# A change to a kernel

A Trainium2 kernel in raw Bass. Each change is traced through the code before it is run; then its result is given, and at the end why.

## The inputs

From the reference program:

~~~python
kernel_name = 'mk_vit_tower_cls_d1_tok_img768_r4_0d3323'
~~~

The reference program's inputs, by name, type and shape:

~~~text
x: float32 [16, 128, 128, 3]
cls_tok: float32 [1, 1, 192]
L0_tok_W: float32 [768, 192]
L0_tok_b: float32 [192]
L0_attn_w_qkv: float32 [192, 768]
L0_attn_temp: float32 [12, 1]
L0_attn_w_out: float32 [768, 192]
L0_attn_b_out: float32 [192]
L0_ffn_ln1_g: float32 [192]
L0_ffn_ln1_b: float32 [192]
L0_ffn_W1: float32 [768, 192]
L0_ffn_b1: float32 [768]
L0_ffn_ln2_g: float32 [768]
L0_ffn_ln2_b: float32 [768]
L0_ffn_W2: float32 [192, 768]
L0_ffn_b2: float32 [192]
L0_ffn_sparsity: float32 []
~~~

## The kernel

This version passes the check below. Parts that the changes do not touch are left out, as marked.

~~~python
from contextlib import ExitStack
import numpy as np
import concourse.bass as bass
from concourse import mybir
from concourse.alu_op_type import AluOpType as ALU
ACT = mybir.ActivationFunctionType
AX = mybir.AxisListType
F32 = mybir.dt.float32
BF16 = mybir.dt.bfloat16
I32 = mybir.dt.int32
F16 = mybir.dt.float16
U16 = mybir.dt.uint16
P = 128
BATCH = 16
PATCHES = 64
SEQ = PATCHES + 1
D = 192
HALF = D // 2
HID = 768
C = HID // P
HEADS = 12
IPT = P // PATCHES
TILES = BATCH // IPT
EPS = 1e-5
N_W = HID * D
WCOLS = N_W // P
HI_ROUNDS = 15
LO_ROUNDS = 16
ROUNDS = HI_ROUNDS + LO_ROUNDS
BIG = 3.0e38
LIFT = 2.0 ** 127
ROUND_MAGIC = 1.5 * 2.0 ** 23
KEYS = 2 * WCOLS
MCH = KEYS // P
ONES_CH = 11
ONES_COLS = ONES_CH * P
SIGN_COLS = KEYS - ONES_COLS
EARLY = 2
ATTN_PLAN = [(0, 1, 2, 3), (0, 2, 3), (0, 1, 2, 3), (0, 1, 2, 3), (0, 1, 2, 3), (0, 1)]
assert EARLY + TILES + sum(map(len, ATTN_PLAN)) == ROUNDS and len(ATTN_PLAN) == TILES - 2
LAST_ROUNDS = len(ATTN_PLAN) - 1
PROJECT_0 = 2
HCOLS = 4
CLS_WITH = 4
def head_row(h):
    c = h // 2
    return 32 * (c % 4) + 2 * (c // 4) + h % 2
def vit_block(nc, x_t, cls_tok, tok_w, rows3, w_qkv, temp_cols, w_out, ln1_gb, w1_flat, w1_t, b1,
              ln2_gb, w2_t, sparsity, head_cols, rows_ident, out):
    ctx = ExitStack()
    with ctx:
        def sb(name, shape, dt=F32):
            return ctx.enter_context(nc.sbuf_tensor(name, shape, dt))
        def pb(name, shape, dt=F32):
            return ctx.enter_context(nc.psum_tensor(name, shape, dt))
        def sem(name):
            return ctx.enter_context(nc.semaphore(name))
# ... lines 58 to 61 left out
        wqkv_sb = sb("wqkv_sb", [HALF, 2, HID])
        wout_sb = sb("wout_sb", [P, C, D])
        temp_rows_sb = sb("temp_rows_sb", [P, C, 32])
        ln1gb_sb = sb("ln1gb_sb", [HALF, 2, 2])
        ln2gb_sb = sb("ln2gb_sb", [P, 2, C])
        hcols_sb = sb("hcols_sb", [P, C, 32])
        tcols = sb("tcols", [P, C, 32])
        ri_sb = sb("ri_sb", [P, C + 1, P])
        hrows_sb = ri_sb[:, 0:C, :]
        ident = ri_sb[:, C, :]
        ones = sb("ones", [P, P])
        ones_bf = sb("ones_bf", [P, P], BF16)
        filler = sb("filler", [P, 512], BF16)
# ... lines 75 to 91 left out
        invm = sb("invm", [P, 12, 32])
        nmx = sb("nmx", [P, 2])
        ex = sb("ex", [P, 2, SEQ])
        sm = sb("sm", [P, 2])
        rsm = sb("rsm", [P, 2])
        pi = sb("pi", [P, 2, SEQ + 1])
        sp = sb("sp", [P, 2])
        wp = sb("wp", [P, 2, 2, 6, SEQ])
        wwp = sb("wwp", [P, 2, 6, SEQ])
        ds = sb("ds", [P, 12])
        inv_sum = sb("inv_sum", [P, 12])
        att = sb("att", [P, 3, 12])
        oT = sb("oT", [P, 2, C, P])
# ... lines 105 to 127 left out
        gl = sb("gl", [P, 2, C, P + BATCH])
        glsq = sb("glsq", [P, 2, C, P + BATCH])
        b1_rest = glsq[0:1, :, :, :].rearrange("p i c n -> p (i c n)")[:, 0:HID]
        b1_parts = gl[0:1, :, :, :].rearrange("p i c n -> p (i c n)").bitcast(BF16)[:, 0:3 * HID]\
            .rearrange("p (j n) -> p j n", n=HID)
        gsum = sb("gsum", [P, 2, P + BATCH])
        mom = sb("mom", [P, 2, 2])
        ms = sb("ms", [P, 2, 4])
        fin = sb("fin", [P, 2, D])
        w2f_sb = sb("w2f_sb", [P, C, D])
        flat = sb("flat", [P, KEYS])
        absw = sb("absw", [P, KEYS])
        hi16 = sb("hi16", [P, KEYS], U16)
        lo16 = sb("lo16", [P, KEYS], U16)
        wide = sb("wide", [P, KEYS])
        cmask = sb("cmask", [P, KEYS], BF16)
# ... lines 144 to 159 left out
        ps_w = pb("ps_w", [P, 2, 512])
        ps_b = pb("ps_b", [P, 2, 512])
        ps_l = pb("ps_l", [P, 512])
        ps_o = pb("ps_o", [P, 512])
        ps_t = pb("ps_t", [P, 512])
        ps_c = pb("ps_c", [P, 512])
        cnt_part = ps_c[:, 0:2]
        cnt_all = ps_c[:, 4:6]
        cnt_own = ps_c[:, 4:5]
        asum_all = ps_c[:, 8:10]
        q_all = ps_c[:, 12:13]
        x_in = [sem(f"x_in{t}") for t in range(TILES)]
        tokw_in = sem("tokw_in")
        consts_in = sem("consts_in")
# ... lines 174 to 195 left out
        w_copied = sem("w_copied")
        wsq_ready = sem("wsq_ready")
        norm_step = sem("norm_step")
        invm_ready = sem("invm_ready")
        logits_done = sem("logits_done")
        tcols_ready = sem("tcols_ready")
        nmx_ready = sem("nmx_ready")
        rsm_ready = sem("rsm_ready")
        pi_scaled = sem("pi_scaled")
        exp_done = sem("exp_done")
        pi_ready = sem("pi_ready")
        spread_done = sem("spread_done")
        wp_ready = sem("wp_ready")
# ... lines 209 to 261 left out
        N_ATTN = 3
        N_FFN = 5
        CLS = TILES
        JOBS = [(t, 0, P) for t in range(TILES)]
        JOBS.insert(CLS_WITH + 1, (CLS, P, BATCH))
        NJ = len(JOBS)
# ... lines 268 to 271 left out
        def job(i):
            t, col, n = JOBS[i]
            return t, CLS_WITH if t == CLS else t, col, n, h1c[:] if t == CLS else h1[:, t, :]
        def last_job(t):
            return t + 2 if t >= CLS_WITH else t + 1
        def width(t):
            return P + BATCH if t == CLS_WITH else P
        def above(m, n=P):
            return sel[0:n, 10, m:m + 1]
        def below(m, n=P):
            return sel[0:n, 11, m:m + 1]
        def hid_half(i):
            return slice(i * HID // 2, (i + 1) * HID // 2)
        def stores_before(i, j):
            return sum(1 if t == CLS else IPT for t, _, _ in JOBS[i:j:2])
        @block.sync
        def _(sp):
# ... lines 289 to 310 left out
            for i, (t, _, n) in enumerate(JOBS):
                sp.wait_ge(fin_step, 2 * (i + 1))
                if t == CLS:
                    sp.dma_start(out[:, 0, :], fin[0:n, i % 2, :]).then_inc(stored[i % 2], 16)
                else:
                    for b in range(IPT):
                        sp.dma_start(out[IPT * t + b, 1:SEQ, :],
                                     fin[PATCHES * b:PATCHES * (b + 1), i % 2, :]).then_inc(stored[i % 2], 16)
            for i in range(2):
                sp.wait_ge(stored[i], 16 * stores_before(i, NJ))
        def turn_bank(f):
            return ps_t if f % 2 == 0 else ps_b[:, 0, :]
        def embed_bank(t):
            return (ps_o, ps_b[:, 1, :], ps_l)[t % 3]
        def ffn_turn_bank(j):
            return ps_c if j % 2 == 0 else ps_l
        def hidden_bank(j):
            return ps_w if j % 2 == 0 else ps_b
        def contract_bank(j):
            return ps_t if j % 2 == 0 else ps_o
        def cands(r):
            return r + 1 if r < HI_ROUNDS else r + 2
        def key_scale(r):
            return 2.0 ** (r - HI_ROUNDS if r < HI_ROUNDS else r - ROUNDS)
        @block.tensor
        def _(pe):
            def count(r, both=False):
                pe.wait_ge(mask_ready, r + 1)
                chunks = MCH if both else ONES_CH
                for k in range(chunks):
                    last = nc.tensor.matmul(cnt_part, cmask[:, k * P:(k + 1) * P], twos_bf[:, int(both), :],
                                            start=(k == 0), stop=(k == chunks - 1))
                last.then_inc(part_done, 1)
            def total(r, both=False):
                pe.wait_ge(part_copied, r + 1)
                if not both:
                    nc.tensor.matmul(cnt_own, to_own[:], part[:, 2:3], start=True, stop=False)
                    nc.tensor.matmul(cnt_own, to_first[:], part[:, 0:1], start=False, stop=False)
                    last = nc.tensor.matmul(cnt_own, to_second[:], part[:, 1:2], start=False, stop=True)
                else:
                    last = nc.tensor.matmul(cnt_all, ones_bf[:], part[:, 0:2], start=True, stop=True)
                last.then_inc(count_done, 1)
            def fill(bank, n):
                for _ in range(n):
                    nc.tensor.matmul(bank, filler[:, 0:P], filler[:], start=True, stop=True)
# ... lines 356 to 362 left out
                dst = embed_bank(t)[:, 0:D]
                for k in ks:
                    last = nc.tensor.matmul(dst, x_sb[:, t, k, :], tokw_sb[:, k, :],
                                            start=(k == 0), stop=(k == C - 1))
                if ks[-1] == C - 1:
                    last.then_inc(tok_done, 1)
            def turn_hn(f):
                n = BATCH if f == 0 else P
                pe.wait_ge(hn_ready, f + 1)
                if f >= 2:
                    pe.wait_ge(hT_ready, f - 1)
                for k in range(2):
                    last = nc.tensor.transpose(turn_bank(f)[0:HALF, k * P:k * P + n],
                                               hn[0:n, f % 2, k * HALF:(k + 1) * HALF], ident[0:n, 0:n])
                last.then_inc(hn_turned, 1)
            def project(t, cs):
                if cs[0] == 0:
                    pe.wait_ge(hT_ready, t + 2)
                    if t == 0:
                        pe.wait_ge(wqkv_in, 32)
                    else:
                        pe.wait_ge(w_copied, t)
                n = P + 1 if t == 0 else P
                at = t * P + (t > 0)
                for c in cs:
                    for k in range(2):
                        last = nc.tensor.matmul(ps_w[:, c // 3, (c % 3) * n:(c % 3 + 1) * n],
                                                wqkv_sb[:, k, c * P:(c + 1) * P], hT_all[:, k, at:at + n],
                                                start=(k == 0), stop=(k == 1))
                if cs[-1] == C - 1:
                    last.then_inc(w_done, 1)
            def logits(t):
                pe.wait_ge(invm_ready, t + 1)
                if t == 0:
                    pe.wait_ge(h0_ready, TILES - 2)
                else:
                    pe.wait_ge(exp_done, 2 * t)
                for b in range(IPT):
                    for c in range(C):
                        j = 2 * (c % 3) + b
                        g = 32 * (c % 4)
                        last = nc.tensor.matmul(ps_l[g:g + 32, b * SEQ:(b + 1) * SEQ],
                                                invm[:, (c // 3) * 6 + j, :], wsq[:, t % 2, c // 3, j, :],
                                                start=(c < 4), stop=(c + 4 >= C), tile_position=(0, g))
                last.then_inc(logits_done, 1)
            def spread(t, cs):
                if cs[0] == 0:
                    pe.wait_ge(pi_ready, t + 1)
                    if t == 0:
                        pe.wait_ge(h0_ready, TILES)
                        pe.wait_ge(hT_ready, TILES + 1)
                    else:
                        pe.wait_ge(inv_sum_ready, t)
                for c in cs:
                    last = nc.tensor.matmul(ps_b[:, c // 3, (c % 3) * 2 * (SEQ + 1):(c % 3 + 1) * 2 * (SEQ + 1)],
                                            hrows_sb[:, c, :], pi[:, :, :].rearrange("h b n -> h (b n)"),
                                            start=True, stop=True)
                if cs[-1] == C - 1:
                    last.then_inc(spread_done, 1)
            def combine(t, cs):
                if cs[0] == 0:
                    pe.wait_ge(oT_ready, t + 1)
# ... lines 425 to 433 left out
            def combine_cls():
                pe.wait_ge(ocls_ready, TILES)
                pe.wait_ge(h1_ready, TILES)
                for c in range(C):
                    last = nc.tensor.matmul(ps_o[0:BATCH, 0:D], ocls[:, c, :], wout_sb[:, c, :],
                                            start=(c == 0), stop=(c == C - 1))
                last.then_inc(out_done, 1)
            def beta_row():
                pe.wait_ge(tern_step, 3)
                pe.wait_ge(bet_ready, 1)
                for c in range(C):
                    nc.tensor.matmul(ps_t[:, 0:D], bet_b[:, c, :], w2q[:, c, :], start=(c == 0), stop=(c == C - 1))
            def column_sums():
                pe.wait_ge(w2g_ready, C)
                for c in range(C):
                    last = nc.tensor.matmul(ps_t[:, D:2 * D], ones[:], w2g[:, c, 0:D],
                                            start=(c == 0), stop=(c == C - 1))
                last.then_inc(rows_done, 1)
            def spread_next():
                pe.wait_ge(next_ready, 1)
                nc.tensor.transpose(ps_t[:, P:2 * P], s_own.to_broadcast([P, P]), ident)
                nc.tensor.transpose(ps_t[:, 0:P], sel[:, 0, 0:1].to_broadcast([P, P]), ident).then_inc(next_all, 1)
            def turn_yn(t):
                pe.wait_ge(yn_ready, t + 1)
# ... lines 458 to 498 left out
            def contract(i):
# ... lines 500 to 512 left out
                nc.tensor.matmul(dst[0:n, D + 1:D + 2], gsum[:, ht % 2, at:at + n], ones[:, 0:1],
                                 start=True, stop=True).then_inc(ffn_done, 1)
            pe.wait_ge(ones_set, 3)
            pe.wait_ge(filler_set, 1)
            pe.wait_ge(q_in, 16)
            nc.tensor.transpose(q_all, q_row[:].to_broadcast([1, P]), ones[0:1, 0:1]).then_inc(q_spread, 1)
            embed(0, range(C))
            fill(ps_w[:, 0, :], 4)
            for r in range(EARLY):
# ... lines 522 to 524 left out
                fill(ps_w[:, 0, :], 3)
            pe.wait_ge(consts_in, 16)
            for t in range(TILES):
                if 1 <= t < TILES - 1:
# ... lines 529 to 532 left out
                    project(0, range(2 * (t - PROJECT_0), 2 * (t - PROJECT_0) + 2))
                elif t == TILES - 1:
                    project(1, range(0, 4))
                count(EARLY + t)
                turn_hn(t)
                total(EARLY + t)
            logits(0)
            project(1, range(4, C))
            turn_hn(TILES)
            for s in range(TILES):
                rr = rounds_of.get(s, {})
                ahead = s + 1 < TILES
                if s == 1:
# ... lines 546 to 619 left out
        def _(act):
            act.dma_start(q_row[:], sparsity.partition_broadcast(1)).then_inc(q_in, 16)
            act.dma_start(tokw_sb[:], tok_w).then_inc(tokw_in, 16)
            for r in range(2):
                act.dma_start(flat[PATCHES:P, r * WCOLS:(r + 1) * WCOLS],
                              w2_t.rearrange("(p r) c n -> p r (c n)", r=2)[:, r, :]).then_inc(flat_in, 16)
            act.dma_start(ri_sb[:], rows_ident).then_inc(consts_in, 16)
            act.dma_start(temp_rows_sb[:], temp_cols.partition_broadcast(P)).then_inc(attn_in, 16)
            act.dma_start(hcols_sb[:], head_cols).then_inc(attn_in, 16)
            def signs_of(r):
                act.wait_ge(cand_ready, cands(r))
                if r == 0:
                    act.wait_ge(halves_ready, 1)
                keys = hi16 if r < HI_ROUNDS else lo16
                with nc.allow_low_precision(reason="whole numbers up to SIGN_COLS are exact in float16"):
                    nc.scalar.activation(signs[:], keys[:, ONES_COLS:], ACT.Sign, bias=cand[:], scale=-key_scale(r),
                                         accum_out=part[:, 2:3])
            def copy_part(r):
                act.wait_ge(part_done, r + 1)
                nc.scalar.copy(part[:, 0:2], cnt_part).then_inc(part_copied, 1)
            def copy_hT(f):
                act.wait_ge(hn_turned, f + 1)
                src = turn_bank(f)[0:HALF, 0:2 * P].rearrange("p (k n) -> p k n", k=2)
                if f == 0:
                    nc.scalar.copy(hT_all[:, :, P:P + 1], src[:, :, 0:1]).then_inc(hT_ready, 1)
                else:
                    at = (f - 1) * P + (f > 1)
                    nc.scalar.copy(hT_all[:, :, at:at + P], src).then_inc(hT_ready, 1)
            def w_parts(t):
                if t == 0:
                    for b in range(IPT):
                        src = ps_w[:, :, 0:3 * (P + 1)].rearrange("p k (c n) -> p k c n", n=P + 1)
                        yield (src[:, :, :, b * PATCHES:(b + 1) * PATCHES],
                               lambda buf, b=b: buf[:, 0].rearrange("p k (c b) n -> p k c b n", b=IPT)
                               [:, :, :, b, 0:PATCHES])
                else:
                    yield (ps_w[:, :, 0:3 * P].rearrange("p k (j n) -> p k j n", n=PATCHES),
                           lambda buf: buf[:, t % 2, :, :, 0:PATCHES])
            def square_w(t):
                act.wait_ge(w_done, t + 1)
                if t >= 2:
                    act.wait_ge(logits_done, t - 1)
                    act.wait_ge(wwp_ready, t - 1)
                for src, at in w_parts(t):
                    last = nc.scalar.activation(at(wsq), src, ACT.Square)
                last.then_inc(wsq_ready, 1)
            def copy_w(t):
                if t >= 2:
                    act.wait_ge(wp_ready, t - 1)
                for src, at in w_parts(t):
                    last = nc.scalar.copy(at(w_s), src)
                last.then_inc(w_copied, 1)
            def exps(t):
                act.wait_ge(nmx_ready, t + 1)
                for b in range(IPT):
                    nc.scalar.activation(ex[:, b, :], ps_l[:, b * SEQ:(b + 1) * SEQ], ACT.Exp, bias=nmx[:, b:b + 1],
                                         accum_out=sm[:, b:b + 1]).then_inc(exp_done, 1)
            def scale_pi(t):
                act.wait_ge(rsm_ready, t + 1)
                if t >= 1:
                    act.wait_ge(spread_done, t)
                for b in range(IPT):
                    nc.scalar.activation(pi[:, b, 0:SEQ], ex[:, b, :], ACT.Copy, scale=rsm[:, b:b + 1],
                                         accum_out=sp[:, b:b + 1]).then_inc(pi_scaled, 1)
            def spread_beta():
                act.wait_ge(gb_ready, 2)
                nc.scalar.copy(bet_b[:], gb2_s[:, 1, :].unsqueeze(2).to_broadcast([P, C, P])).then_inc(bet_ready, 1)
            def take_yT(t):
                n = width(t)
# ... lines 689 to 697 left out
                act.wait_ge(yT_ready, 2 * t + 2)
                nc.scalar.copy(y_parts[0:HALF, t % 2, 0, :, 0:n], yT[:, t % 2, :, 0:n]).then_inc(y_first, 1)
            def gelu(t):
                n = width(t)
# ... lines 702 to 711 left out
            def signs_w1(half):
                if half == 0:
                    act.wait_ge(ffn_in, 16 * N_FFN)
                    act.wait_ge(select_step, 13)
                cols = hid_half(half)
                for i, edge in enumerate((below, above)):
                    nc.scalar.activation(w1signs[:, i, :, cols], w1t_sb[:, :, cols], ACT.Sign, bias=edge(0, HALF))\
                        .then_inc(w_signed, 1)
            def signs_w2():
                for i, edge in enumerate((below, above)):
                    nc.scalar.activation(w2signs[:, i], w2f_sb[:], ACT.Sign, bias=edge(1)).then_inc(w_signed, 1)
            def gamma_w2():
                act.wait_ge(gb_ready, 2)
                act.wait_ge(tern_step, 3)
                for c in range(C):
                    nc.scalar.activation(w2g[:, c, 0:D], w2q[:, c, :], ACT.Copy, scale=gb2_s[:, 0, c:c + 1])\
                        .then_inc(w2g_ready, 1)
            def lift_hi(m):
                act.wait_ge(halves_ready, 1)
                cols = slice(m * WCOLS, (m + 1) * WCOLS)
                nc.scalar.activation(hi_value[:, cols], hi16[:, cols], ACT.Copy, scale=65536.0)\
                    .then_inc(hi_value_ready, 1)
            def magnitudes():
                nc.scalar.activation(absw[:], flat[:], ACT.Abs, accum_out=asum_own[:]).then_inc(abs_done, 1)
# ... lines 736 to 738 left out
                copy_part(r)
            for t in range(TILES):
                r = EARLY + t
                signs_of(r)
                copy_part(r)
                copy_hT(t)
                if t == 1:
                    act.wait_ge(flat_in, 64)
                    magnitudes()
                if t == PROJECT_0 + 2:
                    act.wait_ge(w_done, 1)
                    nc.scalar.copy(wcls[:], ps_w[:, :, 0:3 * (P + 1)].rearrange("p k (c n) -> p k c n", n=P + 1)
                                   [:, :, :, P]).then_inc(wcls_copied, 1)
# ... lines 752 to 795 left out
        def _(pool):
            def rstd_front(f):
                i = f % 2
                n = BATCH if f == 0 else P
                pool.wait_ge(st0_step, 2 * f + 2)
                if f >= 2:
                    pool.wait_ge(hn_ready, f - 1)
                nc.gpsimd.tensor_scalar(rs0[0:n, i, 0:1], mv0[0:n, i, 1:2], EPS, None, ALU.add).then_inc(rs0_step, 1)
                pool.wait_ge(rs0_step, 2 * f + 1)
                nc.gpsimd.tensor_tensor(rs0[0:n, i, 1:2], rs0[0:n, i, 0:1], neg_half[0:n, :], ALU.pow)\
                    .then_inc(rs0_step, 1)
            def add_bias(f):
                pool.wait_ge(hn_ready, f + 1)
                if f == 0:
                    nc.gpsimd.tensor_tensor(h0c[:], h0c[:], bout_sb[0:BATCH, :], ALU.add).then_inc(bias_in_h0, 1)
                else:
                    nc.gpsimd.tensor_tensor(h0[:, f - 1, :], h0[:, f - 1, :], bout_sb, ALU.add)\
                        .then_inc(bias_in_h0, 1)
            def spread_cls():
                pool.wait_ge(wcls_copied, 1)
                for i in range(2):
                    for b in range(IPT):
                        nc.gpsimd.tensor_copy(
                            w_s[:, i, :, :, PATCHES].rearrange("p k (c b) -> p k c b", b=IPT)[:, :, :, b], wcls[:])\
                            .then_inc(wcls_spread, 1)
                        nc.gpsimd.tensor_tensor(
                            wsq[:, i, :, :, PATCHES].rearrange("p k (c b) -> p k c b", b=IPT)[:, :, :, b],
                            wcls[:], wcls[:], ALU.mult).then_inc(wcls_spread, 1)
            def plus_one(t):
                pool.wait_ge(ds_ready, t + 1)
                nc.gpsimd.tensor_tensor(att[:, 0, :], ds[:], inv_sum[:], ALU.mult).then_inc(att_step, 1)
                pool.wait_ge(att_step, 2 * t + 1)
                nc.gpsimd.tensor_scalar(att[:, 1, :], att[:, 0, :], -1.0, -1.0, ALU.mult, ALU.add)\
                    .then_inc(att_step, 1)
            def attend(t):
                pool.wait_ge(att_ready, t + 1)
                pool.wait_ge(wp_ready, t + 1)
                if t >= 2:
                    pool.wait_ge(out_done, t - 1)
                src = wp[:, t % 2].rearrange("p k j n -> p (k j) n")
                dst = oT[:, t % 2, :, :].rearrange("p c (b n) -> p (c b) n", b=IPT)
                nc.gpsimd.tensor_tensor(dst, src[:, :, 0:PATCHES],
                                        att[:, 2, :].unsqueeze(2).to_broadcast([P, 12, PATCHES]), ALU.mult)\
                    .then_inc(oT_ready, 1)
                nc.gpsimd.tensor_tensor(ocls[:, :, IPT * t:IPT * (t + 1)],
                                        src[:, :, PATCHES].rearrange("p (c b) -> p c b", b=IPT),
                                        att[:, 2, :].rearrange("p (c b) -> p c b", b=IPT), ALU.mult)\
                    .then_inc(ocls_ready, 1)
            def split_y_0():
                pool.wait_ge(y_first, 1)
                first, second, third = (y_parts[0:HALF, 0, j, :, 0:P] for j in range(3))
                nc.gpsimd.tensor_tensor(second, yT[:, 0, :, 0:P], first, ALU.subtract).then_inc(y0_step, 1)
                nc.gpsimd.tensor_tensor(y0_rest[:], yT[:, 0, :, 0:P], first, ALU.subtract).then_inc(y0_step, 1)
                pool.wait_ge(y0_step, 2)
                nc.gpsimd.tensor_tensor(third, y0_rest[:], second, ALU.subtract).then_inc(y0_step, 1)
            def split_b1():
                pool.wait_ge(b1_in, 16)
                nc.gpsimd.tensor_copy(b1_parts[:, 0, :], b1_rest).then_inc(b1_step, 1)
                pool.wait_ge(b1_step, 1)
                for j in range(2):
                    nc.gpsimd.tensor_tensor(b1_rest, b1_rest, b1_parts[:, j, :], ALU.subtract).then_inc(b1_step, 1)
                    pool.wait_ge(b1_step, 2 * j + 2)
                    nc.gpsimd.tensor_copy(b1_parts[:, j + 1, :], b1_rest).then_inc(b1_step, 1)
                    pool.wait_ge(b1_step, 2 * j + 3)
            def rstd_mid(t):
                n = BATCH if t == CLS else P
                pool.wait_ge(st1_step, 2 * t + 2)
                nc.gpsimd.tensor_scalar(rs1[0:n, t, 0:1], mv1[0:n, t, 1:2], 1.0 + EPS, EPS * EPS, ALU.mult, ALU.add)\
                    .then_inc(rs1_step, 1)
                pool.wait_ge(rs1_step, 2 * t + 1)
                nc.gpsimd.tensor_tensor(rs1[0:n, t, 1:2], rs1[0:n, t, 0:1], neg_half[0:n, :], ALU.pow)\
                    .then_inc(rs1_step, 1)
            def moments(i):
                n = job(i)[3]
                b = i % 2
                pool.wait_ge(mom_ready, i + 1)
                if i >= 2:
                    pool.wait_ge(fin_step, 2 * (i - 1))
                nc.gpsimd.tensor_tensor(ms[0:n, b, 0:1], mom[0:n, b, 0:1], mom[0:n, b, 0:1], ALU.mult)\
                    .then_inc(ms_step, 1)
                pool.wait_ge(ms_step, 5 * i + 1)
                nc.gpsimd.tensor_tensor(ms[0:n, b, 1:2], mom[0:n, b, 1:2], ms[0:n, b, 0:1], ALU.subtract)\
                    .then_inc(ms_step, 1)
                pool.wait_ge(ms_step, 5 * i + 2)
                nc.gpsimd.tensor_scalar(ms[0:n, b, 0:1], ms[0:n, b, 1:2], 0.0, EPS, ALU.max, ALU.add)\
                    .then_inc(ms_step, 1)
                pool.wait_ge(ms_step, 5 * i + 3)
                nc.gpsimd.tensor_tensor(ms[0:n, b, 2:3], ms[0:n, b, 0:1], neg_half[0:n, :], ALU.pow)\
                    .then_inc(ms_step, 1)
                pool.wait_ge(ms_step, 5 * i + 4)
                nc.gpsimd.tensor_tensor(ms[0:n, b, 3:4], mom[0:n, b, 0:1], ms[0:n, b, 2:3], ALU.mult)\
                    .then_inc(ms_step, 1)
            def add_crow(i):
                _, _, _, n, h = job(i)
                pool.wait_ge(rows_ready, 2)
                if i == CLS_WITH + 1:
                    pool.wait_ge(ync_ready, 1)
                else:
                    pool.wait_ge(yn_ready, i + 1 if i <= CLS_WITH else i)
                nc.gpsimd.tensor_tensor(h, h, crow[0:n, :], ALU.add).then_inc(crow_in_h1, 1)
            nc.gpsimd.memset(filler[:], 1.0).then_inc(filler_set, 1)
            nc.gpsimd.memset(invm[:], 0.0).then_inc(memsets, 1)
            nc.gpsimd.memset(neg_half[:], -0.5).then_inc(memsets, 1)
            nc.gpsimd.memset(w2g[:, :, D:D + 1], 1.0).then_inc(memsets, 1)
            pool.wait_ge(memsets, 4)
            pool.wait_ge(row_in, 32)
            rstd_front(0)
            add_bias(0)
            for t in range(TILES):
                rstd_front(t + 1)
                add_bias(t + 1)
                if t == PROJECT_0 + 2:
                    spread_cls()
            split_b1()
            for t in range(TILES):
                if t == TILES - 2:
                    split_y_0()
                if t >= 2:
                    rstd_mid(t - 2)
                plus_one(t)
                attend(t)
            rstd_mid(TILES - 2)
            rstd_mid(TILES - 1)
            rstd_mid(CLS)
            for i in range(NJ):
                add_crow(i)
                moments(i)
        @block.vector
        def _(dve):
# ... lines 925 to 938 left out
            def first_cands(rounds):
                nc.vector.memset(cand[:], 0.5 - 0.5 ** (rounds + 1)).then_inc(cand_ready, 1)
# ... lines 941 to 943 left out
            def q_op(ins):
                steps[0] += 1
                ins.then_inc(q_step, 1)
                dve.wait_ge(q_step, steps[0])
            def col(i):
                return qs[:, i:i + 1]
# ... lines 950 to 972 left out
            def next_cand(r):
                dve.wait_ge(count_done, r + 1)
                dve.wait_ge(base_ready, r + 1)
                nc.vector.scalar_tensor_tensor(cand[:], cnt_own, col(8), base[:], ALU.is_le, ALU.add)\
                    .then_inc(cand_ready, 1)
            def next_masks(r):
                if r == HI_ROUNDS - 1:
                    dve.wait_ge(cand_ready, cands(r) + 1)
                    low_keys()
                if r + 1 < ROUNDS:
                    masks(r + 1)
            def low_keys():
                nc.vector.tensor_scalar(hi_top[:], cand[:], 65536.0, None, ALU.mult).then_inc(low_step, 1)
                dve.wait_ge(low_step, 1)
                dve.wait_ge(hi_value_ready, 2)
                for m in range(2):
                    cols = slice(m * WCOLS, (m + 1) * WCOLS)
                    nc.vector.scalar_tensor_tensor(wide[:, cols], hi_value[:, cols], hi_top[:], words[:, cols, 0],
                                                   ALU.subtract, ALU.add).then_inc(low_step, 1)
                for m in range(2):
                    cols = slice(m * WCOLS, (m + 1) * WCOLS)
# ... lines 994 to 998 left out
            def stats_front(f):
                n = BATCH if f == 0 else P
                if f >= 1:
                    dve.wait_ge(h0_ready, f)
                nc.vector.bn_stats(st0[0:n, f % 2, :], h0c[:] if f == 0 else h0[:, f - 1, :]).then_inc(st0_step, 1)
            def aggr_front(f):
                n = BATCH if f == 0 else P
                dve.wait_ge(st0_step, 2 * f + 1)
                nc.vector.bn_aggr(mv0[0:n, f % 2, :], st0[0:n, f % 2, :]).then_inc(st0_step, 1)
            def take_tok(t):
                dve.wait_ge(tok_done, t + 1)
                src = embed_bank(t)[:, 0:D]
                nc.vector.tensor_tensor(h0[:, t, :], src, tokb_sb, ALU.add).then_inc(h0_ready, 1)
            def norm_front(f):
                n = BATCH if f == 0 else P
                i = f % 2
                src = h0c[:] if f == 0 else h0[:, f - 1, :]
                dve.wait_ge(rs0_step, 2 * f + 2)
                if f >= 2:
                    dve.wait_ge(hn_turned, f - 1)
                nc.vector.tensor_scalar(hn[0:n, i, :], src, mv0[0:n, i, 0:1], rs0[0:n, i, 1:2],
                                        ALU.subtract, ALU.mult).then_inc(hn_ready, 1)
            def temp_cols_in():
                dve.wait_ge(attn_in, 16 * N_ATTN)
                nc.vector.tensor_tensor(tcols[:], hcols_sb[:], temp_rows_sb[:], ALU.mult).then_inc(tcols_ready, 1)
            def norms(t):
                dve.wait_ge(wsq_ready, t + 1)
                if t == 0:
                    dve.wait_ge(wcls_spread, 4 * IPT)
                nc.vector.tensor_reduce(n2[:], wsq[:, t % 2].rearrange("p k j n -> p (k j) n"), AX.X, ALU.add)\
                    .then_inc(norm_step, 1)
            def guard_norms(t):
                dve.wait_ge(norm_step, 3 * t + 1)
                nc.vector.tensor_scalar(inv[:, 0, :], n2[:], 1e-24, None, ALU.max).then_inc(norm_step, 1)
            def invert_norms(t):
                dve.wait_ge(norm_step, 3 * t + 2)
                nc.vector.reciprocal(inv[:, 1, :], inv[:, 0, :]).then_inc(norm_step, 1)
            def place_norms(t):
                dve.wait_ge(norm_step, 3 * t + 3)
                if t == 0:
                    dve.wait_ge(tcols_ready, 1)
                    dve.wait_ge(memsets, 4)
                if t >= 1:
                    dve.wait_ge(logits_done, t)
                nc.vector.tensor_tensor(invm[:, :, 0:HCOLS].rearrange("p (c b) h -> p c b h", b=IPT),
                                        tcols[:, :, 0:HCOLS].unsqueeze(2).to_broadcast([P, C, IPT, HCOLS]),
                                        inv[:, 1, :].rearrange("p (c b) -> p c b", b=IPT).unsqueeze(3)
                                        .to_broadcast([P, C, IPT, HCOLS]), ALU.mult).then_inc(invm_ready, 1)
            def row_max(t):
                dve.wait_ge(logits_done, t + 1)
                nc.vector.tensor_reduce(nmx[:], ps_l[:, 0:IPT * SEQ].rearrange("p (b n) -> p b n", n=SEQ),
                                        AX.X, ALU.max, negate=True).then_inc(nmx_ready, 1)
            def soft_scale(t):
                dve.wait_ge(exp_done, 2 * (t + 1))
                nc.vector.reciprocal(rsm[:], sm[:]).then_inc(rsm_ready, 1)
            def sum_guard(t):
                dve.wait_ge(pi_scaled, 2 * (t + 1))
                nc.vector.tensor_scalar(pi[:, :, SEQ], sp[:], 1e-8, None, ALU.add).then_inc(pi_ready, 1)
            def spread_view():
                return ps_b[:, :, 0:6 * (SEQ + 1)].rearrange("p k (j n) -> p k j n", n=SEQ + 1)
            def weigh(t):
                dve.wait_ge(spread_done, t + 1)
                dve.wait_ge(w_copied, t + 1)
                if t >= 2:
# ... lines 1063 to 1071 left out
            def sum_dots(t):
                dve.wait_ge(wwp_ready, t + 1)
                dve.wait_ge(inv_sum_ready, t + 1)
                nc.vector.tensor_reduce(ds[:], wwp[:].rearrange("p k j n -> p (k j) n"), AX.X, ALU.add)\
                    .then_inc(ds_ready, 1)
            def invert_att(t):
                dve.wait_ge(att_step, 2 * t + 2)
                if t >= 1:
                    dve.wait_ge(ocls_ready, t)
                nc.vector.reciprocal(att[:, 2, :], att[:, 1, :]).then_inc(att_ready, 1)
            def take_out(t):
                n = P if t < TILES else BATCH
                src = h0[:, t, :] if t < TILES else h0c[:]
                dve.wait_ge(out_done, t + 1)
                dve.wait_ge(bias_in_h0, min(t + 2, TILES + 1))
                nc.vector.tensor_tensor(h1[:, t, :] if t < TILES else h1c[:], ps_o[0:n, 0:D], src, ALU.add)\
                    .then_inc(h1_ready, 1)
            def stats_mid(t):
                n = P if t < TILES else BATCH
                dve.wait_ge(h1_ready, t + 1)
                nc.vector.bn_stats(st1[0:n, t % 2, :], h1[:, t, :] if t < TILES else h1c[:]).then_inc(st1_step, 1)
            def aggr_mid(t):
                n = P if t < TILES else BATCH
                dve.wait_ge(st1_step, 2 * t + 1)
                nc.vector.bn_aggr(mv1[0:n, t, :], st1[0:n, t % 2, :]).then_inc(st1_step, 1)
            def lower_statistic():
                nc.vector.tensor_copy(bits[:, 0:1], hi_top[:]).then_inc(select_step, 1)
                dve.wait_ge(cand_ready, ROUNDS + 2)
                nc.vector.tensor_copy(bits[:, 1:2], cand[:]).then_inc(select_step, 1)
                dve.wait_ge(select_step, 2)
                nc.vector.tensor_tensor(bits[:, 2:3], bits[:, 0:1], bits[:, 1:2], ALU.bitwise_or)\
                    .then_inc(select_step, 1)
            def low_masks():
                dve.wait_ge(abs_done, 1)
                dve.wait_ge(part_done, ROUNDS)
                dve.wait_ge(select_step, 3)
                nc.vector.tensor_scalar(cmask[:], absw[:], s_own, LIFT, ALU.is_le, ALU.mult).then_inc(mask_ready, 1)
            def smallest_above():
                dve.wait_ge(mask_ready, ROUNDS + 1)
                nc.vector.tensor_tensor_reduce(out=wide[:], in0=cmask[:], in1=absw[:],
                                               scale=1.0, scalar=BIG, op0=ALU.add, op1=ALU.min,
                                               accum_out=sel[:, 0, 0:1]).then_inc(next_ready, 1)
            s_lo = ps_t[:, P:2 * P:PATCHES]
            def compare_counts():
                dve.wait_ge(count_done, ROUNDS + 1)
                nc.vector.tensor_scalar(sel[:, 3, :], cnt_all, 0.5, col(5), ALU.mult, ALU.is_gt)\
                    .then_inc(select_step, 1)
            def choose_low():
                dve.wait_ge(next_all, 1)
                dve.wait_ge(select_step, 4)
                nc.vector.tensor_tensor(sel[:, 4, :], sel[:, 3, :], s_lo, ALU.mult).then_inc(select_step, 1)
                nc.vector.tensor_scalar(sel[:, 5, :], sel[:, 3, :], -1.0, 1.0, ALU.mult, ALU.add).then_inc(select_step, 1)
                nc.vector.tensor_scalar(sel[:, 8, :], s_lo, col(6), None, ALU.mult).then_inc(select_step, 1)
            def least_next():
                dve.wait_ge(next_all, 1)
                nc.vector.tensor_reduce(sel[:, 2, :], ps_t[:, 0:P].rearrange("p (m k) -> p m k", m=2),
                                        AX.X, ALU.min).then_inc(select_step, 1)
            def choose_next():
                dve.wait_ge(select_step, 8)
                nc.vector.tensor_tensor(sel[:, 6, :], sel[:, 5, :], sel[:, 2, :], ALU.mult).then_inc(select_step, 1)
            def take_chosen():
                dve.wait_ge(select_step, 9)
                nc.vector.tensor_tensor(sel[:, 7, :], sel[:, 4, :], sel[:, 6, :], ALU.add).then_inc(select_step, 1)
            def weigh_chosen():
                dve.wait_ge(select_step, 10)
                nc.vector.tensor_scalar(sel[:, 9, :], sel[:, 7, :], col(3), None, ALU.mult).then_inc(select_step, 1)
            def threshold():
                dve.wait_ge(select_step, 11)
                nc.vector.tensor_tensor(sel[:, 10, :], sel[:, 8, :], sel[:, 9, :], ALU.add).then_inc(select_step, 1)
            def negative_threshold():
                dve.wait_ge(select_step, 12)
                nc.vector.tensor_scalar(sel[:, 11, :], sel[:, 10, :], -1.0, None, ALU.mult).then_inc(select_step, 1)
            def ternary_1(half):
                dve.wait_ge(w_signed, 2 * (half + 1))
                cols = hid_half(half)
                nc.vector.scalar_tensor_tensor(w1q[0:HALF, :, cols], w1signs[:, 0, :, cols], 0.0, w1signs[:, 1, :, cols],
                                               ALU.max, ALU.min).then_inc(tern_step, 1)
            def ternary_2():
                dve.wait_ge(w_signed, 6)
                nc.vector.scalar_tensor_tensor(w2q, w2signs[:, 0], 0.0, w2signs[:, 1], ALU.max, ALU.min)\
                    .then_inc(tern_step, 1)
            def scale_gb():
                dve.wait_ge(scale_ready, 1)
                dve.wait_ge(ffn_in, 16 * N_FFN)
                nc.vector.tensor_scalar(gb1_s[:], ln1gb_sb[:], w_scale[0:HALF, 0:1], None, ALU.mult)\
                    .then_inc(gb_ready, 1)
                nc.vector.tensor_scalar(gb2_s[:], ln2gb_sb[:], w_scale[:, 1:2], None, ALU.mult).then_inc(gb_ready, 1)
            def common_rows():
                dve.wait_ge(rows_done, 1)
                nc.vector.tensor_tensor(crow[:], ps_t[:, 0:D], b2_sb, ALU.add).then_inc(rows_ready, 1)
                nc.vector.tensor_scalar(cg[:], ps_t[:, D:2 * D], -1.0, None, ALU.mult).then_inc(rows_ready, 1)
            def norm_mid(t):
                src, dst, n = (h1c[:], ync[:], BATCH) if t == CLS else (h1[:, t, :], yn[:, t % 2, :], P)
                dve.wait_ge(rs1_step, 2 * t + 2)
                if 2 <= t < TILES:
                    dve.wait_ge(yn_turned, t - 1)
                nc.vector.tensor_scalar(dst, src, mv1[0:n, t, 0:1], rs1[0:n, t, 1:2], ALU.subtract, ALU.mult)\
                    .then_inc(ync_ready if t == CLS else yn_ready, 1)
# ... lines 1170 to 1178 left out
            def sum_squares(t):
                n = width(t)
                dve.wait_ge(glsq_ready, t + 1)
                if t >= 2:
                    dve.wait_ge(ffn_done, last_job(t - 2))
                nc.vector.tensor_reduce(gsum[:, t % 2, 0:n], glsq[:, t % 2, :, 0:n].rearrange("p c n -> p n c"),
                                        AX.X, ALU.add).then_inc(gsum_ready, 1)
            def take_moments(i):
                n = job(i)[3]
                dve.wait_ge(ffn_done, i + 1)
                if i >= 2:
                    dve.wait_ge(ms_step, 5 * (i - 1))
                nc.vector.tensor_scalar(mom[0:n, i % 2, :], contract_bank(i)[0:n, D:D + 2], 1.0 / HID, None, ALU.mult)\
                    .then_inc(mom_ready, 1)
            def add_product(i):
# ... lines 1194 to 1199 left out
                nc.vector.scalar_tensor_tensor(fin[0:n, b, :], contract_bank(i)[0:n, 0:D], ms[0:n, b, 2:3], h,
                                               ALU.mult, ALU.add).then_inc(fin_step, 1)
            def take_mean_off(i):
                n = job(i)[3]
                b = i % 2
                dve.wait_ge(ms_step, 5 * (i + 1))
                dve.wait_ge(fin_step, 2 * i + 1)
                nc.vector.scalar_tensor_tensor(fin[0:n, b, :], cg[0:n, :], ms[0:n, b, 3:4], fin[0:n, b, :],
                                               ALU.mult, ALU.add).then_inc(fin_step, 1)
            masks(0)
            dve.wait_ge(row_in, 32)
# ... lines 1211 to 1217 left out
            for t in range(TILES):
# ... lines 1219 to 1224 left out
                    invert_norms(0)
                aggr_front(t + 1)
                next_masks(EARLY + t)
                if t == PROJECT_0 + 4:
                    place_norms(0)
                norm_front(t + 1)
                if t == PROJECT_0 + 1:
                    temp_cols_in()
                if t == PROJECT_0 + 3:
                    norms(0)
            dve.wait_ge(abs_done, 1)
            nc.vector.tensor_scalar(asum[:], twos_bf[:, 0, :], asum_own[:], None, ALU.mult).then_inc(asum_ready, 1)
            for s in range(LAST_ROUNDS + 1):
                rr = rounds_of[s]
# ... lines 1239 to 1247 left out
                if s == 1:
                    nc.vector.tensor_scalar(w_scale[:], asum_all, 0.5 / N_W, None, ALU.mult).then_inc(scale_ready, 1)
                    sum_guard(s)
                if 0 in rr:
# ... lines 1252 to 1362 left out
def kernel(x, cls_tok, L0_tok_W, L0_tok_b, L0_attn_w_qkv, L0_attn_temp, L0_attn_w_out, L0_attn_b_out, L0_ffn_ln1_g,
# ... lines 1364 to 1366 left out
    def chunks(a, rows):
        a = np.asarray(a)
        return a.reshape(a.shape[0] // rows, rows, -1).transpose(1, 0, 2)
# ... lines 1370 to 1398 left out
    for name, a in ins.items():
        a = np.ascontiguousarray(a)
        arrays[f"in_{name}"] = a
        args[name] = nc.dram_tensor(f"in_{name}", a.shape, mybir.dt.from_np(a.dtype), kind="ExternalInput").ap()
    out = nc.dram_tensor("out_0", (BATCH, SEQ, D), F32, kind="ExternalOutput").ap()
# ... lines 1404 to 1407 left out
~~~

## The check

Each version is built for the chip and then run in the instruction-level simulator with its race detector on. The run must end, and the outputs must be finite and agree with the reference within bounds. A version can fail by a data race, a semaphore race, a deadlock, NaN or inf, wrong values, a read of memory that it has not written, or a refusal by the build. The simulator fills memory that was never written with NaN and refuses most reads of bytes that still belong to an earlier tile.

## Change 1, to the kernel above

~~~diff
--- before.py
+++ after.py
@@ -40,7 +40,7 @@
 assert EARLY + TILES + sum(map(len, ATTN_PLAN)) == ROUNDS and len(ATTN_PLAN) == TILES - 2
 LAST_ROUNDS = len(ATTN_PLAN) - 1
 PROJECT_0 = 2
-HCOLS = 4
+HCOLS = 12
 CLS_WITH = 4
 def head_row(h):
     c = h // 2
@@ -65,7 +65,7 @@
         ln1gb_sb = sb("ln1gb_sb", [HALF, 2, 2])
         ln2gb_sb = sb("ln2gb_sb", [P, 2, C])
         hcols_sb = sb("hcols_sb", [P, C, 32])
-        tcols = sb("tcols", [P, C, 32])
+        tcols = sb("tcols", [P, C, HCOLS])
         ri_sb = sb("ri_sb", [P, C + 1, P])
         hrows_sb = ri_sb[:, 0:C, :]
         ident = ri_sb[:, C, :]
@@ -95,6 +95,10 @@
         sm = sb("sm", [P, 2])
         rsm = sb("rsm", [P, 2])
         pi = sb("pi", [P, 2, SEQ + 1])
+        pi_low = sb("pi_low", [P, 2, SEQ + 1])
+        pi_part = sb("pi_part", [P, 2, SEQ + 1])
+        not_first = sb("not_first", [P, 1])
+        not_second = sb("not_second", [P, 1])
         sp = sb("sp", [P, 2])
         wp = sb("wp", [P, 2, 2, 6, SEQ])
         wwp = sb("wwp", [P, 2, 6, SEQ])
@@ -131,9 +135,11 @@
         b1_parts = gl[0:1, :, :, :].rearrange("p i c n -> p (i c n)").bitcast(BF16)[:, 0:3 * HID]\
             .rearrange("p (j n) -> p j n", n=HID)
         gsum = sb("gsum", [P, 2, P + BATCH])
+        thrice = gsum[:, :, :].rearrange("p i n -> p (i n)")[:, 0:P]
         mom = sb("mom", [P, 2, 2])
         ms = sb("ms", [P, 2, 4])
         fin = sb("fin", [P, 2, D])
+        hrows_bf = fin[:, :, :].rearrange("p i n -> p (i n)").bitcast(BF16).rearrange("p (c n) -> p c n", n=P)
         w2f_sb = sb("w2f_sb", [P, C, D])
         flat = sb("flat", [P, KEYS])
         absw = sb("absw", [P, KEYS])
@@ -163,6 +169,7 @@
         ps_o = pb("ps_o", [P, 512])
         ps_t = pb("ps_t", [P, 512])
         ps_c = pb("ps_c", [P, 512])
+        pi_top = pi_part[:, :, :].rearrange("p b n -> p (b n)").bitcast(BF16).rearrange("p (n e) -> p n e", e=2)[:, :, 1]
         cnt_part = ps_c[:, 0:2]
         cnt_all = ps_c[:, 4:6]
         cnt_own = ps_c[:, 4:5]
@@ -199,6 +206,12 @@
         invm_ready = sem("invm_ready")
         logits_done = sem("logits_done")
         tcols_ready = sem("tcols_ready")
+        thrice_ready = sem("thrice_ready")
+        hrows_turned = sem("hrows_turned")
+        hrows_ready = sem("hrows_ready")
+        part_rows = sem("part_rows")
+        pi_low_ready = sem("pi_low_ready")
+        pi_part_ready = sem("pi_part_ready")
         nmx_ready = sem("nmx_ready")
         rsm_ready = sem("rsm_ready")
         pi_scaled = sem("pi_scaled")
@@ -320,6 +333,10 @@
                 sp.wait_ge(stored[i], 16 * stores_before(i, NJ))
         def turn_bank(f):
             return ps_t if f % 2 == 0 else ps_b[:, 0, :]
+        hrows_bank = [bank[:, 256:512] for bank in (ps_c, ps_t, ps_b[:, 0, :])]
+        def top(tile):
+            return tile[:, :, :].rearrange("p b n -> p (b n)").bitcast(BF16)\
+                .rearrange("p (b n e) -> p b n e", b=IPT, e=2)[:, :, :, 1]
         def embed_bank(t):
             return (ps_o, ps_b[:, 1, :], ps_l)[t % 3]
         def ffn_turn_bank(j):
@@ -366,6 +383,11 @@
                                             start=(k == 0), stop=(k == C - 1))
                 if ks[-1] == C - 1:
                     last.then_inc(tok_done, 1)
+            def turn_hrows():
+                pe.wait_ge(thrice_ready, 3)
+                for i, bank in enumerate(hrows_bank):
+                    nc.tensor.matmul(bank, thrice, hrows_sb[:, 2 * i:2 * i + 2, :].rearrange("p c n -> p (c n)"),
+                                     start=True, stop=True).then_inc(hrows_turned, 1)
             def turn_hn(f):
                 n = BATCH if f == 0 else P
                 pe.wait_ge(hn_ready, f + 1)
@@ -407,15 +429,16 @@
                 last.then_inc(logits_done, 1)
             def spread(t, cs):
                 if cs[0] == 0:
-                    pe.wait_ge(pi_ready, t + 1)
+                    pe.wait_ge(pi_part_ready, t + 1)
                     if t == 0:
+                        pe.wait_ge(hrows_ready, 3)
                         pe.wait_ge(h0_ready, TILES)
                         pe.wait_ge(hT_ready, TILES + 1)
                     else:
                         pe.wait_ge(inv_sum_ready, t)
                 for c in cs:
                     last = nc.tensor.matmul(ps_b[:, c // 3, (c % 3) * 2 * (SEQ + 1):(c % 3 + 1) * 2 * (SEQ + 1)],
-                                            hrows_sb[:, c, :], pi[:, :, :].rearrange("h b n -> h (b n)"),
+                                            hrows_bf[:, c, :], pi_top,
                                             start=True, stop=True)
                 if cs[-1] == C - 1:
                     last.then_inc(spread_done, 1)
@@ -536,6 +559,8 @@
                 count(EARLY + t)
                 turn_hn(t)
                 total(EARLY + t)
+                if t == PROJECT_0:
+                    turn_hrows()
             logits(0)
             project(1, range(4, C))
             turn_hn(TILES)
@@ -645,6 +670,11 @@
                 else:
                     at = (f - 1) * P + (f > 1)
                     nc.scalar.copy(hT_all[:, :, at:at + P], src).then_inc(hT_ready, 1)
+            def round_hrows():
+                for i, bank in enumerate(hrows_bank):
+                    act.wait_ge(hrows_turned, i + 1)
+                    nc.scalar.copy(hrows_bf[:, 2 * i:2 * i + 2, :].rearrange("p c n -> p (c n)"), bank)\
+                        .then_inc(hrows_ready, 1)
             def w_parts(t):
                 if t == 0:
                     for b in range(IPT):
@@ -677,7 +707,7 @@
             def scale_pi(t):
                 act.wait_ge(rsm_ready, t + 1)
                 if t >= 1:
-                    act.wait_ge(spread_done, t)
+                    act.wait_ge(pi_low_ready, t)
                 for b in range(IPT):
                     nc.scalar.activation(pi[:, b, 0:SEQ], ex[:, b, :], ACT.Copy, scale=rsm[:, b:b + 1],
                                          accum_out=sp[:, b:b + 1]).then_inc(pi_scaled, 1)
@@ -742,6 +772,8 @@
                 signs_of(r)
                 copy_part(r)
                 copy_hT(t)
+                if t == PROJECT_0 + 1:
+                    round_hrows()
                 if t == 1:
                     act.wait_ge(flat_in, 64)
                     magnitudes()
@@ -804,6 +836,25 @@
                 pool.wait_ge(rs0_step, 2 * f + 1)
                 nc.gpsimd.tensor_tensor(rs0[0:n, i, 1:2], rs0[0:n, i, 0:1], neg_half[0:n, :], ALU.pow)\
                     .then_inc(rs0_step, 1)
+            def three_times():
+                pool.wait_ge(consts_in, 16)
+                nc.gpsimd.tensor_copy(thrice[:, 0:4], ident[:, 0:4]).then_inc(thrice_ready, 1)
+                nc.gpsimd.tensor_tensor(thrice[:, 4:P], ident[:, 4:P], ident[:, 0:P - 4], ALU.add)\
+                    .then_inc(thrice_ready, 1)
+                pool.wait_ge(thrice_ready, 2)
+                nc.gpsimd.tensor_tensor(thrice[:, 8:P], thrice[:, 8:P], ident[:, 0:P - 8], ALU.add)\
+                    .then_inc(thrice_ready, 1)
+            def split_pi(t):
+                pool.wait_ge(pi_ready, t + 1)
+                if t == 0:
+                    pool.wait_ge(part_rows, 2)
+                if t >= 1:
+                    pool.wait_ge(spread_done, t)
+                nc.gpsimd.scalar_tensor_tensor(pi_low[:], top(pi), not_first[:], pi[:], ALU.mult, ALU.add)\
+                    .then_inc(pi_low_ready, 1)
+                pool.wait_ge(pi_low_ready, t + 1)
+                nc.gpsimd.scalar_tensor_tensor(pi_part[:], top(pi_low), not_second[:], pi_low[:], ALU.mult, ALU.add)\
+                    .then_inc(pi_part_ready, 1)
             def add_bias(f):
                 pool.wait_ge(hn_ready, f + 1)
                 if f == 0:
@@ -898,6 +949,7 @@
             nc.gpsimd.memset(neg_half[:], -0.5).then_inc(memsets, 1)
             nc.gpsimd.memset(w2g[:, :, D:D + 1], 1.0).then_inc(memsets, 1)
             pool.wait_ge(memsets, 4)
+            three_times()
             pool.wait_ge(row_in, 32)
             rstd_front(0)
             add_bias(0)
@@ -907,11 +959,14 @@
                 if t == PROJECT_0 + 2:
                     spread_cls()
             split_b1()
+            split_pi(0)
             for t in range(TILES):
                 if t == TILES - 2:
                     split_y_0()
                 if t >= 2:
                     rstd_mid(t - 2)
+                if t + 1 < TILES:
+                    split_pi(t + 1)
                 plus_one(t)
                 attend(t)
             rstd_mid(TILES - 2)
@@ -1020,7 +1075,15 @@
                                         ALU.subtract, ALU.mult).then_inc(hn_ready, 1)
             def temp_cols_in():
                 dve.wait_ge(attn_in, 16 * N_ATTN)
-                nc.vector.tensor_tensor(tcols[:], hcols_sb[:], temp_rows_sb[:], ALU.mult).then_inc(tcols_ready, 1)
+                nc.vector.tensor_tensor(tcols[:].rearrange("p c (j h) -> p c j h", j=3),
+                                        hcols_sb[:, :, 0:4].unsqueeze(2).to_broadcast([P, C, 3, 4]),
+                                        temp_rows_sb[:, :, 0:4].unsqueeze(2).to_broadcast([P, C, 3, 4]), ALU.mult)\
+                    .then_inc(tcols_ready, 1)
+            def part_masks():
+                dve.wait_ge(consts_in, 16)
+                rows = ident.rearrange("p (g i) -> p g i", i=32)
+                nc.vector.tensor_reduce(not_first[:], rows[:, :, 4:12], AX.XY, ALU.add, negate=True).then_inc(part_rows, 1)
+                nc.vector.tensor_reduce(not_second[:], rows[:, :, 8:12], AX.XY, ALU.add, negate=True).then_inc(part_rows, 1)
             def norms(t):
                 dve.wait_ge(wsq_ready, t + 1)
                 if t == 0:
@@ -1228,6 +1291,8 @@
                 if t == PROJECT_0 + 4:
                     place_norms(0)
                 norm_front(t + 1)
+                if t == PROJECT_0:
+                    part_masks()
                 if t == PROJECT_0 + 1:
                     temp_cols_in()
                 if t == PROJECT_0 + 3:
~~~

### Trace

1. The diff in order.
- `HCOLS` goes from 4 to 12, and `tcols` shrinks to `[P, C, 12]`.
- New SBUF: `pi_low`, `pi_part`, `not_first`, `not_second`.
- Aliases: `thrice` over `gsum`, `hrows_bf` over `fin`, `pi_top` over `pi_part`. New semaphores: six.
- `hrows_bank` is columns 256:512 of `ps_c`, `ps_t` and `ps_b[:, 0]`.
- PE gains `turn_hrows` after `total` at t = 2. `spread` now waits on `pi_part_ready` and `hrows_ready`, and takes bf16 operands.
- ACT gains `round_hrows` at t = 3. `scale_pi` waits on `pi_low_ready`.
- Pool gains `three_times` and `split_pi`. DVE gains `part_masks` and a new `temp_cols_in`.

2. Is `tcols` filled where it is read? `temp_cols_in` writes c, j, h at 12c + 4j + h, which is all 72 elements. Both inputs are slices 0:4 broadcast over j. `place_norms` reads `tcols[:, :, 0:12]` as `[P, C, 2, 12]` and writes columns 0..11 of `invm`. Columns 12..31 keep the memset zero. So logits rows 4..7 and 8..11 of each 32-row group copy rows 0..3. The logits matmuls already write all 32 rows of each group, so no row is unwritten.

3. Does `thrice` give three copies? Column m holds ident[m] + ident[m-4] + ident[m-8]. The copy of 0:4 and the sum into 4:128 each increment `thrice_ready`. Pool waits for 2 before reading back 8:128, as consecutive Pool operations require. PE waits for 3. `consts_in` reaches 16 from an unconditional ACT DMA. The product is hrows[m] + hrows[m-4] + hrows[m-8]. `head_row` gives rows 0..3 of each group, so rows 0..11 repeat them, provided the host array is nonzero only there. The host lines are left out.

4. The masks: `rows[:, :, 4:12]` is `[P, 4, 8]`. Reduced and negated it is -1 on group rows 4..11 and 0 elsewhere. `not_second` is -1 on rows 8..11. `part_rows` reaches 2 and Pool waits for 2 before the first split.

5. The split: `top(pi)` is the high 16 bits of each fp32, 2 x 66 elements at step 2. On rows 0..3 `pi_part` is pi. On rows 4..7 it is pi minus its top, and on rows 8..11 two tops are removed. Taking the high half again in `pi_top` gives 8 + 8 + 8 significant bits. The entries of `hrows_bf` are 0 or 1, exact in bf16, so the fp32 PSUM sum rebuilds pi. `pi[:, :, SEQ]` is split the same way. Values agree.

6. Shapes: `fin` is 384 fp32, so 768 bf16 = 6 x 128. `pi_top` is `[P, 132]`, and three outputs reach column 396 of a 512-column bank. Both operands are bf16. `scalar_tensor_tensor` on Pool has SBUF operands only, and its scalars are `[P, 1]`.

7. Reuse over tiles, t = 0, 1, 7. `scale_pi(1)` waits `pi_low_ready` ≥ 1, and the first split operation is the only reader of `pi`. `sum_guard(1)` follows `pi_scaled` ≥ 4. `split_pi(1)` waits `spread_done` ≥ 1, which covers the PE read of `pi_part` and the Pool read of `pi_low`. `split_pi(7)` waits `pi_ready` 8 and `spread_done` 7. No slot is overwritten early.

8. When are the aliases overwritten? `fin` is first written by `add_product`, partly left out. Its operand `ms` comes from `moments`, which Pool runs after `attend(7)`. That waits `wp_ready` 8, which follows `spread_done` 8. `gsum` is written by `sum_squares(0)`, many PE/DVE handshakes after the t = 2 matmuls. Other aliases in unprinted declarations cannot be judged.

9. Could Pool's order lock? `split_pi(t + 1)` now precedes `plus_one(t)`, so DVE must reach `sum_guard(t + 1)` before `invert_att(t)`. At t = 6 `split_y_0` precedes `split_pi(7)`, so `y_first` must not depend on `spread(7)`. The driver loops of PE, ACT and DVE are left out. The printed `sum_guard(s)` near the head of step 1 is compatible with this order, and no printed cycle exists. The PE, ACT waits on `hrows_turned` and `hrows_ready` go forward only: PE issues `turn_hrows` at t = 2 and ACT waits at t = 3.

10. PSUM bytes: `turn_hn` uses columns 0..255 of `ps_t` and `ps_b[:, 0]`, and the counts use columns below 13 of `ps_c`. Columns 256:512 are disjoint. `spread(0)` overlaps `ps_b[:, 0, 256:396]` and waits `hrows_ready` 3. `start=True` clears bits over a whole bank, but `count` and `total` have closed their groups by then, and the later ones start with their own `start=True`.

11. Banks: does anything order `turn_hrows` against readers in the same bank? After `total(4)`, DVE's `next_cand(4)` reads `cnt_own` in `ps_c`. PE passes `thrice_ready` 3 at once and writes `ps_c[:, 256:512]`. ACT's `copy_hT(2)` may likewise read `ps_t` during the second matmul, and `round_hrows` reads `ps_c` beside `total(5)`. The Trainium skill's PSUM page says such same-bank, same-quadrant accesses by two engines collide even at other columns. So a bank-level check would stop here.

12. Does the passing code show whether that level is checked? At s = 1 DVE reads `asum_all` (`ps_c[:, 8:10]`), and where that falls against that step's round 0 is left out. The mask for that round appears to be issued by the preceding `next_masks`, so PE's `count` may write `ps_c[:, 0:2]` at that time. The order of the asum matmul is left out, so this is only a pointer: same-bank, disjoint-column sharing seems already present in a version that passes. It lowers the suspicion without removing it.

13. Space: `tcols` gives back 480 bytes per partition, and the new tiles add about 1064. The growth is small and the total cannot be formed from the printed lines.

14. Weighing: arithmetic, byte-level ordering, first writes and shapes all hold. The riskiest access is the `turn_hrows` write to `ps_c[:, 256:512]` beside `next_cand`'s read; at byte level the disjoint columns 4:5 and 256:512 close it, at bank level it stays open. Pool's new order in unprinted loops is second. The forecast is a pass, with a bank conflict as the main alternative.

Verdict before the run: it passes the check (chance of passing: 61 in 100).

### Result

The version was refused by the build.

~~~text
ValueError: I-2063: Engine Pool is invalid for TensorScalarPtr instruction. Must be DVE. A scalar_tensor_tensor runs only on the Vector engine (DVE), and the compiler refuses the program. Use nc.vector.scalar_tensor_tensor
  line 1469, in kernel: vit_block(nc, out=out, **args)
  line 827, in vit_block: @block.gpsimd
  line 962, in _: split_pi(0)
  line 853, in split_pi: nc.gpsimd.scalar_tensor_tensor(pi_low[:], top(pi), not_first[:], pi[:], ALU.mult, ALU.add)\
~~~

## Trying a fix

The build refuses the instruction itself: I-2063 says a `scalar_tensor_tensor`, emitted as TensorScalarPtr, runs only on DVE. Message line 853 is the `pi_low` operation in `split_pi`, reached from `split_pi(0)` at line 962. The change added it to Pool; step 6 checked only operand placement and shapes. The `pi_part` operation has the same slip and would be refused next. No other printed Pool line uses this call.

The repair must compute top * mask + value with operations Pool accepts. Moving it to DVE would put `spread_done` waits into a largely unprinted driver. On Pool, a `tensor_tensor` multiply by the broadcast mask and an add suffice. Each pair needs a wait between its halves, so both semaphores count two per tile, and `scale_pi` and `spread` must wait for the second.

~~~diff
--- before.py
+++ after.py
@@ -430,5 +430,5 @@
             def spread(t, cs):
                 if cs[0] == 0:
-                    pe.wait_ge(pi_part_ready, t + 1)
+                    pe.wait_ge(pi_part_ready, 2 * (t + 1))
                     if t == 0:
                         pe.wait_ge(hrows_ready, 3)
@@ -708,5 +708,5 @@
                 act.wait_ge(rsm_ready, t + 1)
                 if t >= 1:
-                    act.wait_ge(pi_low_ready, t)
+                    act.wait_ge(pi_low_ready, 2 * t)
                 for b in range(IPT):
                     nc.scalar.activation(pi[:, b, 0:SEQ], ex[:, b, :], ACT.Copy, scale=rsm[:, b:b + 1],
@@ -851,9 +851,15 @@
                 if t >= 1:
                     pool.wait_ge(spread_done, t)
-                nc.gpsimd.scalar_tensor_tensor(pi_low[:], top(pi), not_first[:], pi[:], ALU.mult, ALU.add)\
+                nc.gpsimd.tensor_tensor(pi_low[:], top(pi),
+                                        not_first[:].unsqueeze(2).to_broadcast([P, IPT, SEQ + 1]), ALU.mult)\
                     .then_inc(pi_low_ready, 1)
-                pool.wait_ge(pi_low_ready, t + 1)
-                nc.gpsimd.scalar_tensor_tensor(pi_part[:], top(pi_low), not_second[:], pi_low[:], ALU.mult, ALU.add)\
+                pool.wait_ge(pi_low_ready, 2 * t + 1)
+                nc.gpsimd.tensor_tensor(pi_low[:], pi_low[:], pi[:], ALU.add).then_inc(pi_low_ready, 1)
+                pool.wait_ge(pi_low_ready, 2 * t + 2)
+                nc.gpsimd.tensor_tensor(pi_part[:], top(pi_low),
+                                        not_second[:].unsqueeze(2).to_broadcast([P, IPT, SEQ + 1]), ALU.mult)\
                     .then_inc(pi_part_ready, 1)
+                pool.wait_ge(pi_part_ready, 2 * t + 1)
+                nc.gpsimd.tensor_tensor(pi_part[:], pi_part[:], pi_low[:], ALU.add).then_inc(pi_part_ready, 1)
             def add_bias(f):
                 pool.wait_ge(hn_ready, f + 1)
~~~

Pool already runs `tensor_tensor` with mixed dtypes and broadcasts in the passing kernel, so the refusal should go. Counts advance by two per tile, and every later increment follows its waiter through `pi_ready` or `spread_done`. No space is added, and the masked subtraction gives the same values. Still hidden may be a build refusal of the two-axis reduction in `part_masks`, a bank conflict, or a lock from Pool's order against unprinted driver loops. A pass is somewhat likelier than a failure. Chance of passing: 66 in 100.

The patched version failed with a data race.

~~~text
PsumBankConflict: PSUM bank conflict (core 0): Activation READ(ps_t) and the earlier PE WRITE(ps_t) both use PSUM bank 6, partitions 0-31, and nothing orders them: the earlier instruction is PE instruction #119 and engine Activation is only synchronized with PE instructions through #114. Two engines may not access one 2048-byte PSUM bank within the same 32-partition quadrant at the same time, reads included and whether or not their bytes overlap (here partitions 0-127 on PE and 0-95 on Activation): the bank is one single-ported RAM per partition and the hardware does not arbitrate. On trn2 the NEFF runs to completion and NRT reports TRAINIUM_NC_ERROR_TYPE_PSUM_COLLISION (NRT_EXEC_COMPLETED_WITH_ERR, code 1004), a colliding read can return corrupted data and a colliding Activation or DVE write is mostly dropped; measured for every pairing of a PE write, an Activation read or write and a DVE read or write in one block, clean across quadrants and across banks. Order the two with a semaphore wait, or put them on different banks. (neuron-cc's scheduler fences such pairs, in a pass concour
~~~

### A second try, on top of the first

The first try cured its fault: the build now succeeds. The collision it hid is the `ps_t` case of step 11. `turn_hn(2)` ends at PE #114, `total(4)` takes #115 to #117, so #118 and #119 are the first two `turn_hrows` matmuls. `copy_hT(2)`, reading partitions 0-95, waits only for #114, so #119 may write bank 6 meanwhile. The message is cut at its end.

The same slip threatens `next_cand(4)` in `ps_c`, `copy_hT(1)` in `ps_b[:, 0]`, and the `round_hrows` reads beside `total(5)` and `turn_hn(4)`. The matmuls need a slot with all three banks quiet. At t = 3, before `total`, waits for `part_copied` 6 and `hT_ready` 4 end ACT's reads, and DVE waits for `total(5)`. PE then waits for `hrows_ready` 3.

~~~diff
--- before.py
+++ after.py
@@ -384,9 +384,12 @@
                 if ks[-1] == C - 1:
                     last.then_inc(tok_done, 1)
-            def turn_hrows():
+            def turn_hrows(t):
                 pe.wait_ge(thrice_ready, 3)
+                pe.wait_ge(part_copied, EARLY + t + 1)
+                pe.wait_ge(hT_ready, t + 1)
                 for i, bank in enumerate(hrows_bank):
                     nc.tensor.matmul(bank, thrice, hrows_sb[:, 2 * i:2 * i + 2, :].rearrange("p c n -> p (c n)"),
                                      start=True, stop=True).then_inc(hrows_turned, 1)
+                pe.wait_ge(hrows_ready, 3)
             def turn_hn(f):
                 n = BATCH if f == 0 else P
@@ -559,7 +562,7 @@
                 count(EARLY + t)
                 turn_hn(t)
+                if t == PROJECT_0 + 1:
+                    turn_hrows(t)
                 total(EARLY + t)
-                if t == PROJECT_0:
-                    turn_hrows()
             logits(0)
             project(1, range(4, C))
~~~

ACT at t = 3 already runs `copy_part(5)`, `copy_hT(3)`, then `round_hrows`, none of which needs `total(5)`, so the new waits close no cycle. Each matmul finds its bank already read, and `total(5)` and `turn_hn(4)` start after the rounding copies. Both waited counts can rise further only after PE moves on. No space is added. Pool's order against the unprinted loops and any later hidden fault remain; a pass is likely. Chance of passing: 80 in 100.

The patched version passed the check.

The run confirms both repairs together; no run tested a single hunk alone, and nothing ran on a chip. The patch cures the faults for the check. Its last wait holds `total(5)` until all three rounding copies are done, although `total(5)` writes only `ps_c`.

"The same slip threatens" is false for `copy_hT(1)`: `total(4)` waits for `copy_part(4)`, which follows it on ACT. "every later increment follows its waiter through `pi_ready` or `spread_done`" omits Pool's own waits, which rest on program order.

## Why change 1 failed

The refusal goes by engine and instruction, so values, waits and shapes play no part. Before the change the printed `scalar_tensor_tensor` calls were all issued on `nc.vector`.

The second rule is the PSUM one: two engines need an order within a bank and quadrant, even at disjoint columns. The older lines had one for `ps_t`: `turn_hn(f)` waits for `hT_ready` `f - 1`, and so for the last copy out of its bank. `turn_hrows` came without such a wait.

On a chip. The build refuses this version, so no program exists and nothing reaches a chip.

The trace in hindsight. Step 6 went wrong. It passed "`scalar_tensor_tensor` on Pool has SBUF operands only, and its scalars are `[P, 1]`", which tests memory and shape but assumes that Pool has the instruction. The printed code pointed the other way: the arithmetic printed under `pool` before the change uses only `tensor_tensor`, `tensor_scalar` and `tensor_copy`.

Step 14 forecast a pass with a bank conflict as the main alternative, so the fault that stopped the build was not among its risks. That alternative was real, and the first try's run reported it. Step 11 had named the pair, `copy_hT(2)` against the second matmul, and rested on the Trainium skill's PSUM page. Step 12 then lowered the suspicion on an order that is left out, as it said itself. The first try's message shows that whole banks are checked, so that pointer misled. Step 14 ranked the `ps_c` access with `next_cand` first, while the one reported was in `ps_t`. In the patched version `turn_hrows` stands where the earlier readers of its banks have finished, and it waits for `round_hrows`.

To carry over. When a change adds a call on `nc.gpsimd`, check that the instruction itself is allowed on Pool before checking its operands: a fused `scalar_tensor_tensor` is refused there, while a separate `tensor_tensor` multiply and add build. When it adds a PSUM access, a read included, look for an order against every other engine's access to that bank and quadrant, because disjoint columns do not help.
